# A change to a kernel

A Trainium2 kernel in raw Bass. Each change is traced through the code before it is run; then its result is given, and at the end why.

## The inputs

The reference program's inputs, by name, type and shape:

~~~text
L0_attn_u: float32 [4, 1024, 256]
L0_attn_in_proj_w: float32 [1288, 256]
L0_attn_conv_w: float32 [768, 1, 4]
L0_attn_conv_b: float32 [768]
L0_attn_dt_bias: float32 [8]
L0_attn_A_log: float32 [3, 8]
L0_attn_D: float32 [8]
L0_attn_norm_w: float32 [512]
L0_attn_out_proj_w: float32 [256, 512]
L0_ffn_gate_w: float32 [8, 256]
L0_ffn_gate_b: float32 [8]
L0_ffn_w1: float32 [8, 256, 352]
L0_ffn_b1: float32 [8, 352]
L0_ffn_w3: float32 [8, 256, 352]
L0_ffn_b3: float32 [8, 352]
L0_ffn_w2: float32 [8, 352, 256]
L0_ffn_b2: float32 [8, 256]
L0_ffn_sw1: float32 [256, 352]
L0_ffn_sb1: float32 [352]
L0_ffn_sw3: float32 [256, 352]
L0_ffn_sb3: float32 [352]
L0_ffn_sw2: float32 [352, 256]
L0_ffn_sb2: float32 [256]
~~~

## The kernel

This version passes the check below. Parts that the changes do not touch are left out, as marked.

~~~python
from contextlib import ExitStack
import concourse.bass as bass
from concourse import mybir
F32 = mybir.dt.float32
F32R = mybir.dt.float32r
I32 = mybir.dt.int32
ALU = mybir.AluOpType
ACT = mybir.ActivationFunctionType
AX = mybir.AxisListType
P = 128
PASSES = ((0, 0), (0, 1), (1, 0))
EPS = 1e-5
# ... lines 13 to 18 left out
def mixer(nc, uT, u, w_in, conv_w, conv_b, rows, norm_w, w_out, x1_dram, xg):
    D, TOK = uT.shape
    KT = D // P
    T = 512
    CH = T // P
    SEQ = 1024
    NBLK = TOK // T
    NSEQ = TOK // SEQ
    H, HD = 8, 64
    DI = H * HD
    CT = (DI + 2 * P) // P
# ... lines 30 to 34 left out
    assert SEQ == 2 * T and CH * H == 32
    with ExitStack() as ctx:
        def sb(name, shape, dt=F32):
            return ctx.enter_context(nc.sbuf_tensor(name, shape, dt))
        def bank(name, cols=512):
            return ctx.enter_context(nc.psum_tensor(name, [P, cols], F32))
        def sem(name):
            return ctx.enter_context(nc.semaphore(name))
        win = sb("win", [P, KT, COLS])
        win_hi = sb("win_hi", [P, KT, DTC], F32R)
        win_lo = sb("win_lo", [P, KT, DTC], F32R)
# ... lines 46 to 48 left out
        cw = sb("cw", [P, CT, TAPS])
        cb = sb("cb", [P, CT])
# ... lines 51 to 56 left out
        after = sb("after", [P, P])
        ones = sb("ones", [P, P])
        ident = sb("ident", [P, P])
# ... lines 60 to 62 left out
        ut = [sb(f"ut{i}", [P, KT, T]) for i in range(2)]
        u_hi = [sb(f"u_hi{i}", [P, KT, T], F32R) for i in range(2)]
        u_lo = [sb(f"u_lo{i}", [P, KT, T], F32R) for i in range(2)]
        pre = [sb(f"pre{i}", [P, CT, TAPS - 1 + T]) for i in range(2)]
        xbc = [sb(f"xbc{i}", [P, CT, T]) for i in range(2)]
# ... lines 68 to 97 left out
        own = sb("own", [P, (NBLK + 1) * CH, 2])
# ... lines 99 to 105 left out
        s_w = sem("s_w")
        ut_in = [sem(f"ut_in{i}") for i in range(2)]
# ... lines 108 to 117 left out
        uhi_done = sem("uhi_done")
# ... lines 119 to 160 left out
        uT_v = uT.rearrange("(k p) (b t) -> b p k t", p=P, t=T)
        u_v = u.rearrange("(b c p) d -> b p c d", p=P, c=CH)
        x1_v = x1_dram.rearrange("b (c p) d -> b p c d", p=P)
        own_rows = xg[0:TOK + T]
        xg_v = own_rows.rearrange("(b c p) d -> b p c d", p=P, c=CH)
        NW = 6
        ITEMS = [[["dt", 0], [1, 2]], [[3], [4]], [[5], ["cs"]], [["z0", "z1"], ["z2", "z3"]]]
        ORDER = [x for slot in ITEMS for half in slot for x in half]
        NI = len(ORDER)
        def after_chunk(j):
            return j + HEAD
        def after_block(n):
            return n + HEAD
        SP_OPS = 14
        def softplus(m, i=SP_OPS):
            return m * SP_OPS + i + 1
        def taps(m, tile, i=TAPS - 1):
            return (m * CT + tile) * (TAPS - 1) + i
# ... lines 179 to 189 stand in the diff
            empty = xg[TOK + T:].rearrange("(t h p) d -> h p t d", p=P, h=2)
            for h in range(2):
                sp.dma_start(empty[h], spare[:, h, :].unsqueeze(1).broadcast_to([P, empty.shape[2], D + 2])).then_inc(xg_set, 16)
            def step(s, par, last):
                n = s * 2 + par
                sp.wait_ge(x1_ready, after_block(n - 2))
                sp.dma_start(ur[par][:], u_v[n]).then_inc(ur_in[par], 16)
                if not last:
                    sp.wait_ge(ip_ps, (n + 1) * NI)
                    sp.dma_start(ut[par][:], uT_v[n + 2]).then_inc(ut_in[par], 16)
# ... lines 200 to 202 left out
            with sp.Fori(0, NSEQ - 1) as s:
# ... lines 204 to 207 left out
            sp.wait_ge(x1_ready, after_block(NBLK - 1))
            sp.dma_start(x1_v[NBLK], x1[1][:]).then_inc(x1_out, 16)
            sp.dma_start(xg_v[NBLK][:, :, 0:D], x1[1][:]).then_inc(x1_out, 16)
            sp.wait_ge(x1_out, 32 * (NBLK + 2))
            sp.wait_ge(xg_set, 48)
        @block.gpsimd
        def _(pool):
            for s_, start in ((steps_ready, 2), (xw_ready, 2), (xd_ready, 2), (y_ready, 2), (g_ready, 2),
                              (ulo_done, 2), (rms_ready, 1), (rs_ready, 1)):
                pool.sem_inc(s_, start)
            pool.sem_inc(x1_out, 32)
            pool.sem_inc(ur_in[1], 16)
            for t, value in ((upto, 1.0), (after, 1.0), (ident, 0.0), (ones, 1.0), (c_eps, EPS), (c_inv, 1.0 / DI),
# ... lines 221 to 224 left out
            pool.wait_ge(s_const, NSET)
            nc.gpsimd.affine_select(out=upto[:], in_=upto[:], compare_op=ALU.is_ge, fill=0.0, base=0,
                                    pattern=[[1, P]], channel_multiplier=-1).then_inc(s_const, 1)
            nc.gpsimd.affine_select(out=after[:], in_=after[:], compare_op=ALU.is_ge, fill=0.0, base=-1,
                                    pattern=[[-1, P]], channel_multiplier=1).then_inc(s_const, 1)
            nc.gpsimd.affine_select(out=ident[:], in_=ident[:], compare_op=ALU.not_equal, fill=1.0, base=0,
                                    pattern=[[-1, P]], channel_multiplier=1).then_inc(s_const, 1)
            nc.gpsimd.memset(spare[:], 0.0).then_inc(s_spare, 1)
            nc.gpsimd.memset(own[:, :, 1], 1.0).then_inc(s_spare, 1)
            nc.gpsimd.iota(own[:, :, 0:1].bitcast(I32), [[P, (NBLK + 1) * CH], [1, 1]], 0, 1).then_inc(s_spare, 1)
# ... lines 235 to 241 stand in the diff
                                        ALU.subtract).then_inc(ulo_done, 1)
            def make_steps(c, n, par, k):
                if k == 0:
                    pool.wait_ge(sp_chain, softplus(n))
                pool.wait_ge(seg_ps, after_chunk(c - 1))
                nc.gpsimd.tensor_tensor(
                    steps[:], upto[:].unsqueeze(1).broadcast_to([P, H, P]),
                    la[par][:, k * H:(k + 1) * H].unsqueeze(2).broadcast_to([P, H, P]), ALU.mult).then_inc(steps_ready, 1)
            def heads(t):
                return t[:].rearrange("p (h d) -> p h d", h=H)
# ... lines 252 to 294 left out
            with pool.Fori(0, NSEQ - 1) as s:
# ... lines 296 to 299 left out
            n = NBLK
            pool.wait_ge(ss_ready, after_chunk(n * CH - 1))
            nc.gpsimd.tensor_tensor(rms[:], ss[1][:], c_inv[:], ALU.mult).then_inc(rms_chain, 1)
            pool.wait_ge(rms_chain, n * 2 + 1)
            nc.gpsimd.tensor_tensor(rms[:], rms[:], c_eps[:], ALU.add).then_inc(rms_chain, 1)
            pool.wait_ge(rms_chain, n * 2 + 2)
            nc.gpsimd.tensor_tensor(rms[:], rms[:], c_mhalf[:], ALU.pow).then_inc(rms_ready, 1)
            norm_scale(n)
        @block.scalar
        def _(act):
# ... lines 310 to 324 stand in the diff
                act.wait_ge(ip_ps, m * NI + j + 1)
                if item == "dt":
                    act.wait_ge(sp_chain, softplus(m - 1))
                    nc.scalar.copy(v_raw[:], b[:, 0:CH * H]).then_inc(ip_ev, 1)
                elif item == "cs":
                    nc.scalar.activation(dec[par][:], b[:, 0:3 * CH * H].rearrange("p (a c) -> p a c", a=3),
                                         ACT.Exp).then_inc(ip_ev, 1)
                elif isinstance(item, str):
                    nc.scalar.activation(zs[par][:, int(item[1]), :], b[:], ACT.Silu).then_inc(ip_ev, 1)
                else:
                    if item == 0:
                        if not (isinstance(m, int) and m == 0):
                            act.wait_ge(yo_ps, after_chunk(m * CH - CH - 1))
                    nc.scalar.copy(pre[par][:, item, TAPS - 1:], b[:])
                    nc.scalar.activation(xbc[par][:, item, :], b[:], ACT.Identity, bias=cb[:, item:item + 1],
                                         scale=cw[:, item, TAPS - 1:TAPS]).then_inc(ip_ev, 1)
# ... lines 341 to 346 left out
            def silu(m, par):
                act.wait_ge(taps_done, taps(m, CT - 1))
# ... lines 349 to 353 left out
            def g_high(c):
                act.wait_ge(gt_ps, after_chunk(c))
                act.wait_ge(out_ps, after_chunk(c - 1))
                nc.scalar.copy(g_hi[:].rearrange("p a b -> p (a b)"), yo_bank[:]).then_inc(ghi_done, 1)
            def take_out(c, par, k):
                act.wait_ge(out_ps, after_chunk(c))
                nc.scalar.copy(x1[par][:, k, :], out_bank).then_inc(out_ev, 1)
            def step(s, par, last):
                n = s * 2 + par
                more = not (last and par == 1)
                for k in range(CH):
# ... lines 365 to 369 left out
                    nc.scalar.copy(xs[:], xt_bank[:]).then_inc(xs_ready, 1)
# ... lines 371 to 376 left out
                    for half in range(2):
                        if more:
                            for item in ITEMS[k][half]:
                                evacuate(n + 1, 1 - par, item)
                    if more and k == 1:
                        softplus_ln(n + 1)
                    if k == 2 and not last:
                        split_hi(n + 2, par, s + 1)
                    if k == 1:
                        act.wait_ge(x1_out, 32 * (n + 1))
# ... lines 387 to 399 stand in the diff
                step(s, 1, False)
            step(NSEQ - 1, 0, True)
            step(NSEQ - 1, 1, True)
            c = NBLK * CH
            square(c - 1, 1, CH - 1)
            g_high(c - 1)
            take_out(c - 1, 1, CH - 1)
        @block.vector
        def _(dve):
            for s_, start in ((cbm_ready, 2), (mt_ready, 2), (y1_done, 2), (t2_done, 2), (st_scaled, 2), (st_ready, 2),
                              (glo_done, 1), (dtw_ready, 2), (sp_chain, 1), (res_done, 1), (stat_done, 1), (mv_ready, 1), (x1_ready, 1)):
                dve.sem_inc(s_, start)
            dve.wait_ge(s_w, 16 * NW)
# ... lines 413 to 422 left out
            nc.vector.tensor_tensor(win_lo[:], win[:, :, 0:DTC], win_hi[:].bitcast(F32), ALU.subtract).then_inc(s_setup_v, 1)
            dve.wait_ge(s_setup_a, 3)
            nc.vector.tensor_tensor(wo_lo[:], wo[:], wo_hi[:].bitcast(F32), ALU.subtract).then_inc(s_setup_v, 1)
# ... lines 426 to 431 left out
            def convolve(s, m, par, tile):
                dve.wait_ge(ip_ev, m * NI + ORDER.index(tile) + 1)
                if par == 1:
                    nc.vector.tensor_copy(pre[1][:, tile, 0:TAPS - 1], pre[0][:, tile, T:T + TAPS - 1]).then_inc(halo_done, 1)
                    dve.wait_ge(halo_done, s * CT + tile + 1)
                for tap in range(TAPS - 1):
                    if tap:
                        dve.wait_ge(taps_done, taps(m, tile, tap))
                    nc.vector.scalar_tensor_tensor(out=xbc[par][:, tile, :], in0=pre[par][:, tile, tap:tap + T],
                                                   scalar=cw[:, tile, tap:tap + 1], in1=xbc[par][:, tile, :],
                                                   op0=ALU.mult, op1=ALU.add).then_inc(taps_done, 1)
            def softplus_a(m):
                dve.wait_ge(ip_ev, m * NI + ORDER.index("dt") + 1)
# ... lines 445 to 462 left out
            def softplus_c(m, par):
                dve.wait_ge(sp_ln, after_block(m))
                dve.wait_ge(sp_chain, softplus(m, 9))
                nc.vector.tensor_tensor(v_q[:], v_l[:], v_q[:], ALU.mult).then_inc(sp_chain, 1)
                dve.wait_ge(sp_chain, softplus(m, 10))
                nc.vector.tensor_tensor(v_q[:], v_q[:], v_p[:], ALU.add).then_inc(sp_chain, 1)
                dve.wait_ge(sp_chain, softplus(m, 11))
                nc.vector.scalar_tensor_tensor(out=dt[par][:], in0=v_dt[:], scalar=0.0, in1=v_q[:], op0=ALU.max,
                                               op1=ALU.add).then_inc(sp_chain, 1)
                dve.wait_ge(sp_chain, softplus(m, 12))
                nc.vector.tensor_tensor(by_chunk(la[par]), by_chunk(dt[par]), by_head(negA[:]), ALU.mult).then_inc(sp_chain, 1)
                dve.wait_ge(sp_chain, softplus(m, 13))
                nc.vector.tensor_scalar(la[par][:], la[par][:], LOG_ZERO, None, ALU.max).then_inc(sp_chain, 1)
            def end_weights(m, par):
                dve.wait_ge(ip_ev, m * NI + ORDER.index("cs") + 1)
                nc.vector.tensor_tensor(dtw[par][:], dt[par][:], dec[par][:, 1, :], ALU.mult).then_inc(dtw_ready, 1)
            def g_low(c):
                dve.wait_ge(ghi_done, after_chunk(c))
                nc.vector.tensor_tensor(g_lo[:].rearrange("p a b -> p (a b)"), yo_bank[:],
                                        g_hi[:].rearrange("p a b -> p (a b)").bitcast(F32), ALU.subtract).then_inc(glo_done, 1)
# ... lines 483 to 500 left out
            def normalise(n, par):
                q = 1 - par
                dve.wait_ge(rs_ready, after_block(n - 1))
                for k in range(CH):
                    ins = nc.vector.tensor_scalar(x1[q][:, k, :], x1[q][:, k, :], mv[:, k, 0:1], rs[:, k:k + 1],
                                                  ALU.subtract, ALU.mult)
# ... lines 507 to 511 left out
            def step(s, par, last):
# ... lines 513 to 515 left out
                for k in range(CH):
# ... lines 517 to 541 left out
                    if more:
# ... lines 543 to 546 left out
                        for half in range(2):
                            for item in ITEMS[k][half]:
                                if isinstance(item, int):
                                    convolve(s + par, m, 1 - par, item)
                        if k == 1:
                            softplus_c(m, 1 - par)
                        if k == 2:
                            end_weights(m, 1 - par)
                    if k == 1:
                        residual(s, n, par)
                    if k == 3:
# ... lines 558 to 566 stand in the diff
                step(s, 1, False)
            step(NSEQ - 1, 0, True)
            step(NSEQ - 1, 1, True)
            g_low(NBLK * CH - 1)
            residual(NSEQ, NBLK, 0)
            normalise(NBLK, 0)
        @block.tensor
        def _(pe):
            for s_, start in ((cb_ps, 2), (xt_ps, 2), (seg_ps, 2), (yo_ps, 2), (ds_ps, 2), (yd_ps, 2), (gt_ps, 1), (out_ps, 1)):
                pe.sem_inc(s_, start)
            pe.wait_ge(s_w, 16 * NW)
            pe.wait_ge(s_const, 17)
            pe.wait_ge(s_setup_v, 6)
            PASSES = ((0, 0), (0, 1), (1, 0))
            w_parts = (win_hi, win_lo)
            def project(m, par, item):
                j = ORDER.index(item)
                b = ip_bank[j % 2]
                u_parts = (u_hi[par], u_lo[par])
                if j == 0:
                    pe.wait_ge(ulo_done, after_block(m))
                if not (isinstance(m, int) and m == 0 and j < 2):
                    pe.wait_ge(ip_ev, m * NI + j - 1)
                if item == "dt":
                    for q in range(CH):
                        for k in range(KT):
                            ins = pe.matmul(b[:, q * H:(q + 1) * H], ut[par][:, k, q * P:(q + 1) * P],
                                            win[:, k, DTC:DTC + H], start=(k == 0), stop=(k == KT - 1))
                elif item == "cs":
# ... lines 596 to 598 left out
                else:
                    for k in range(KT):
                        for a, w in PASSES:
                            if isinstance(item, str):
                                q = int(item[1])
                                lhs, rhs = u_parts[a][:, k, q * P:(q + 1) * P], w_parts[w][:, k, 0:DI]
                            else:
                                lhs = w_parts[w][:, k, DI + item * P:DI + (item + 1) * P]
                                rhs = u_parts[a][:, k, :]
                            ins = pe.matmul(b[:], lhs, rhs, start=(k == 0 and a + w == 0), stop=(k == KT - 1 and a == 1))
                ins.then_inc(ip_ps, 1)
            def g_transposes(c):
                pe.wait_ge(g_ready, after_chunk(c))
                for q in range(OT):
                    ins = pe.transpose(yo_bank[:, q * P:(q + 1) * P], gb[:, q * P:(q + 1) * P], ident[:])
                ins.then_inc(gt_ps, 1)
            def out_project(c):
                for k in range(OT):
                    for a, w in PASSES:
# ... lines 618 to 620 left out
            def step(s, par, last):
                n = s * 2 + par
                more = not (last and par == 1)
                for k in range(CH):
# ... lines 625 to 630 left out
                    pe.transpose(cb_bank[:, P:2 * P], xbc[par][:, TB, tok], ident[:]).then_inc(cb_ps, 1)
                    pe.wait_ge(st_ready, after_chunk(c - 1))
                    for q in range(OT):
                        ins = pe.transpose(xt_bank[:, q * P:(q + 1) * P], xbc[par][:, q, tok], ident[:])
# ... lines 635 to 641 left out
                    if more:
                        for item in ITEMS[k][0]:
                            project(n + 1, 1 - par, item)
# ... lines 645 to 654 left out
                    if more:
                        for item in ITEMS[k][1]:
                            project(n + 1, 1 - par, item)
                    out_project(c - 1)
            for item in ORDER:
                project(0, 0, item)
            with pe.Fori(0, NSEQ - 1) as s:
# ... lines 662 to 665 left out
            c = NBLK * CH
# ... lines 667 to 669 left out
def route(nc, x1_dram, gate, rows, picks, wts, w1, w3, w2):
    slot_a, slot_b, w_a, w_b, eid, eid_f = picks
    D, E = gate.shape
    KT = D // P
# ... lines 674 to 676 left out
    TOK = (x1_dram.shape[0] - 1) * 512
    T = 512
    CH = T // P
    NBLK = TOK // T
    NC = TOK // P
    NS = TOK // TILE
    NR = routed_tiles(TOK, E)
# ... lines 684 to 688 left out
    with ExitStack() as ctx:
        def sb(name, shape, dt=F32):
            return ctx.enter_context(nc.sbuf_tensor(name, shape, dt))
        def sem(name):
            return ctx.enter_context(nc.semaphore(name))
        xk = [sb(f"xk{i}", [P, CH, D]) for i in range(XR)]
        gate_f = sb("gate_f", [P, KT, E])
        gate_hi = sb("gate_hi", [P, KT, E], F32R)
        gate_lo = sb("gate_lo", [P, KT, E], F32R)
        gate_b = sb("gate_b", [P, 48])
        ident = sb("r_ident", [P, P])
        lower = sb("r_lower", [P, P])
        ones = sb("r_ones", [P, P])
        before = sb("before", [P, E, E])
        fills = sb("fills", [P, MAXT])
        tile_ids = sb("tile_ids", [P, NR])
        mx, sm, rc, mn, sb_f, wt = (sb("r_" + n, [P, NC]) for n in ("mx", "sm", "rc", "mn", "sb", "wt"))
        sh, es, sc, bi, rank, sel, cum0, cum1, slot, m, in_a, in_b, prod = (
            sb("r_" + n, [P, NC, E]) for n in ("sh", "es", "sc", "bi", "rank", "sel", "cum0", "cum1", "slot", "m", "in_a", "in_b", "prod"))
        parts = sb("r_parts", [P, 8, KT * T // 2], F32R)
        x_hi, x_lo = ([parts[:, i + j:i + j + 2, :].rearrange("p a (k t) -> p (a k t)", k=1).rearrange("p (k t) -> p k t", k=KT)
# ... lines 710 to 727 stand in the diff
        order = [NE - 1] + list(range(NE - 1))
        def rows2(t, e):
            return t[:, e * HT:(e + 1) * HT, :]
        block = ctx.enter_context(nc.Block())
        @block.sync
        def _(sp):
            for dst, src in ((gate_f, gate.rearrange("(k p) e -> p k e", p=P)), (gate_b, rows.partition_broadcast(P))):
                sp.dma_start(dst[:], src).then_inc(s_w, 16)
            def load(b):
                sp.dma_start(xk[b % XR][:], x_v[b + 1]).then_inc(x_in[b % XR], 16)
            for b in range(NBLK):
# ... lines 739 to 747 left out
        def _(pool):
            for t, value in ((ident[:], 0.0), (lower[:], 1.0), (ones[:], 1.0), (before[:], 1.0), (eid[:, 0:NS], E), (eid_f[:, 0:NS], float(E))):
# ... lines 750 to 753 left out
            nc.gpsimd.affine_select(out=ident[:], in_=ident[:], compare_op=ALU.not_equal, fill=1.0, base=0,
# ... lines 755 to 757 left out
            nc.gpsimd.affine_select(out=before[:], in_=before[:], compare_op=ALU.is_ge, fill=0.0, base=-1,
                                    pattern=[[1, E], [-1, E]], channel_multiplier=0).then_inc(s_const, 1)
            for n, e in enumerate(order[:-SPLIT_V]):
                for i in range(2):
                    pool.wait_ge(w_high, 3 * n + i + 1)
                    nc.gpsimd.tensor_tensor(w13_lo[:, i, :, e, :], w13_lo[:, i, :, e, :].bitcast(F32),
                                            w13_hi[:, i, :, e, :].bitcast(F32), ALU.subtract).then_inc(w_low, 1)
                pool.wait_ge(w_high, 3 * n + 3)
                nc.gpsimd.tensor_tensor(rows2(w2_lo, e), rows2(w2_lo, e).bitcast(F32),
                                        rows2(w2_hi, e).bitcast(F32), ALU.subtract).then_inc(w_low, 1)
        @block.scalar
        def _(act):
            act.wait_ge(s_w, 32)
            nc.scalar.copy(gate_hi[:], gate_f[:]).then_inc(s_set_a, 1)
            act.sem_inc(hi_done, 2)
            def high(b, par):
                act.wait_ge(xt_ps, b + 1)
                act.wait_ge(rt_ps, b + 1)
# ... lines 776 to 784 stand in the diff
                act.wait_ge(w_in[e], 48)
                for i in range(2):
                    nc.scalar.copy(w13_hi[:, i, :, e, :], w13_lo[:, i, :, e, :].bitcast(F32)).then_inc(w_high, 1)
                nc.scalar.copy(rows2(w2_hi, e), rows2(w2_lo, e).bitcast(F32)).then_inc(w_high, 1)
        @block.vector
        def _(dve):
            dve.wait_ge(s_set_a, 1)
            nc.vector.tensor_tensor(gate_lo[:], gate_f[:], gate_hi[:].bitcast(F32), ALU.subtract).then_inc(s_set_v, 1)
            dve.sem_inc(lo_done, 2)
            def low(b, par):
                dve.wait_ge(hi_done, b + 3)
# ... lines 796 to 811 stand in the diff
            nc.vector.reciprocal(rc[:], sm[:]).then_inc(chain, 1)
            dve.wait_ge(chain, 4)
            nc.vector.tensor_tensor(sc[:], es[:], over_e(rc), ALU.mult).then_inc(chain, 1)
            dve.wait_ge(chain, 5)
            nc.vector.tensor_tensor(bi[:], sc[:], gate_b[:, 40:48].unsqueeze(1).broadcast_to([P, NC, E]), ALU.add).then_inc(chain, 1)
            dve.wait_ge(chain, 6)
            mine = bi[:].unsqueeze(3).broadcast_to([P, NC, E, E])
            other = bi[:].unsqueeze(2).broadcast_to([P, NC, E, E])
            nc.vector.tensor_tensor(above, other, mine, ALU.is_gt).then_inc(chain, 1)
            nc.vector.tensor_tensor(equal, other, mine, ALU.is_equal).then_inc(chain, 1)
            dve.wait_ge(chain, 8)
            nc.vector.tensor_tensor(equal, equal.bitcast(F32), before[:].unsqueeze(1).broadcast_to([P, NC, E, E]), ALU.mult).then_inc(chain, 1)
# ... lines 824 to 826 left out
            nc.vector.tensor_reduce(rank[:], above.bitcast(F32), AX.X, ALU.add).then_inc(chain, 1)
# ... lines 828 to 834 left out
            for i in range(5):
                a, b = cums[i % 2], cums[1 - i % 2]
                nc.vector.tensor_copy(b[:, 0:step], a[:, 0:step])
                nc.vector.tensor_tensor(b[:, step:], a[:, step:], a[:, 0:NC - step], ALU.add).then_inc(chain, 1)
# ... lines 839 to 841 left out
            assert step == NC
            nc.vector.tensor_tensor(full[:], cum[:, NC - 1].unsqueeze(2).broadcast_to([P, E, MAXT]),
                                    fills[:].unsqueeze(1).broadcast_to([P, E, MAXT]), ALU.is_gt).then_inc(chain, 1)
            nc.vector.tensor_tensor(free[:], cum[:], total, ALU.subtract).then_inc(chain, 1)
            dve.wait_ge(chain, 20)
            nc.vector.tensor_reduce(ntiles[:], full[:], AX.X, ALU.add).then_inc(chain, 1)
            nc.vector.tensor_tensor(prod[:], free[:], pos, ALU.add).then_inc(chain, 1)
            dve.wait_ge(chain, 22)
            nc.vector.tensor_tensor(base_p[:], ntiles[:].unsqueeze(1).broadcast_to([P, E, E]), before[:], ALU.mult).then_inc(chain, 1)
            dve.wait_ge(chain, 23)
            nc.vector.tensor_reduce(base[:], base_p[:], AX.X, ALU.add).then_inc(chain, 1)
            dve.wait_ge(chain, 24)
            nc.vector.scalar_tensor_tensor(out=slot[:], in0=base[:].unsqueeze(1).broadcast_to([P, NC, E]), scalar=float(TILE),
# ... lines 855 to 857 left out
            nc.vector.tensor_tensor(past[:], tile_ids[:].unsqueeze(2).broadcast_to([P, NR, E]),
                                    ends[:].unsqueeze(1).broadcast_to([P, NR, E]), ALU.is_ge).then_inc(chain, 1)
            nc.vector.scalar_tensor_tensor(out=m[:], in0=slot[:], scalar=BIG, in1=sel[:], op0=ALU.subtract, op1=ALU.mult).then_inc(chain, 1)
            dve.wait_ge(chain, 28)
            nc.vector.tensor_reduce(last[:], past[:], AX.X, ALU.add).then_inc(chain, 1)
            nc.vector.tensor_reduce(mn[:], m[:], AX.X, ALU.min).then_inc(chain, 1)
            dve.wait_ge(chain, 30)
            nc.vector.tensor_scalar(eid[:, NS:NS + NR], last[:], float(E - 1), None, ALU.min)
            nc.vector.tensor_scalar(eid_f[:, NS:NS + NR], last[:], float(E - 1), None, ALU.min).then_inc(chain, 1)
            nc.vector.tensor_scalar(slot_a[:], mn[:], BIG + TOK + T, None, ALU.add).then_inc(chain, 1)
            nc.vector.tensor_tensor(in_a[:], m[:], over_e(mn), ALU.is_equal).then_inc(chain, 1)
            dve.wait_ge(chain, 33)
            nc.vector.tensor_tensor(in_b[:], sel[:], in_a[:], ALU.subtract).then_inc(chain, 1)
            nc.vector.tensor_tensor(prod[:], sc[:], in_a[:], ALU.mult).then_inc(chain, 1)
            dve.wait_ge(chain, 35)
            nc.vector.tensor_reduce(w_a[:], prod[:], AX.X, ALU.add).then_inc(chain, 1)
# ... lines 874 to 876 left out
            nc.vector.tensor_reduce(sb_f[:], slot[:], AX.X, ALU.add).then_inc(chain, 1)
            dve.wait_ge(chain, 39)
            nc.vector.tensor_reduce(w_b[:], prod[:], AX.X, ALU.add).then_inc(chain, 1)
            nc.vector.tensor_scalar(slot_b[:], sb_f[:], float(TOK + T), None, ALU.add).then_inc(chain, 1)
            for n in range(NE - SPLIT_V, NE):
                e = order[n]
                for i in range(2):
                    dve.wait_ge(w_high, 3 * n + i + 1)
                    nc.vector.tensor_tensor(w13_lo[:, i, :, e, :], w13_lo[:, i, :, e, :].bitcast(F32),
                                            w13_hi[:, i, :, e, :].bitcast(F32), ALU.subtract).then_inc(w_low, 1)
                dve.wait_ge(w_high, 3 * n + 3)
                nc.vector.tensor_tensor(rows2(w2_lo, e), rows2(w2_lo, e).bitcast(F32),
# ... lines 889 to 894 stand in the diff
            x_parts, gate_parts = (x_hi, x_lo), (gate_hi, gate_lo)
            def transposes(s, j):
                b = s * XR + j
                pe.wait_ge(x_in[j % XR], (s + j // XR + 1) * 16)
                pe.wait_ge(lo_done, b + 1)
                for k in range(KT):
                    for c in range(CH):
                        ins = pe.transpose(xt_bank[j % 2][k][:, c * P:(c + 1) * P], xk[j % XR][:, c, k * P:(k + 1) * P], ident[:])
# ... lines 903 to 915 stand in the diff
                    transposes(s, j + 1)
                    logits(s * XR + j, j % 2)
            s = NBLK // XR - 1
            for j in range(XR):
                if j + 1 < XR:
                    transposes(s, j + 1)
                logits(s * XR + j, j % 2)
            pe.wait_ge(chain, 12)
            flat = sel[:].rearrange("p c e -> p (c e)")
            for i, mask in enumerate((lower, ones)):
                ins = pe.matmul(cnt_bank[:, i].rearrange("p c e -> p (c e)"), mask[:], flat, start=True, stop=True)
            ins.then_inc(cnt_ps, 1)
def experts(nc, wts, picks, xg, acc, biases):
    w13_hi, w13_lo, w2_hi, w2_lo = wts
    slot_a, slot_b, w_a, w_b, eid, eid_f = picks
    KT = w13_hi.shape[2]
# ... lines 932 to 934 left out
    D = w2_hi.shape[2]
    TOK = acc.shape[0] - 512
# ... lines 937 to 945 left out
    with ExitStack() as ctx:
        def sb(name, shape, dt=F32):
            return ctx.enter_context(nc.sbuf_tensor(name, shape, dt))
        def bank(name, cols=512):
            return ctx.enter_context(nc.psum_tensor(name, [P, cols], F32))
        def sem(name):
            return ctx.enter_context(nc.semaphore(name))
        ident = sb("ident2", [P, P])
        xin = [sb(f"xin{i}", [P, HV, D + 2]) for i in range(2)]
        x_hi = [sb(f"x_hi{i}", [P, KT, TILE], F32R) for i in range(2)]
        x_lo = [sb(f"x_lo{i}", [P, KT, TILE], F32R) for i in range(2)]
# ... lines 957 to 992 left out
        def pipeline(eng, prepare, hidden, close, turn):
# ... lines 994 to 997 left out
            with eng.Fori(0, NT // U) as s:
# ... lines 999 to 1013 left out
        block = ctx.enter_context(nc.Block())
        @block.sync
        def _(sp):
# ... lines 1017 to 1026 left out
            with sp.Fori(0, NSTEP - 1) as s:
# ... lines 1028 to 1034 left out
            with sp.Fori(NSTEP, NT // U) as s:
# ... lines 1036 to 1039 left out
        def _(pool):
            pool.sem_inc(gone, HEAD)
            for t, value in ((ident[:], 0.0), (is_hi[:], 1.0), (is_lo[:], 1.0), (bias_f, 0.0), (g[0][:], 0.0), (g[1][:], 0.0)):
# ... lines 1043 to 1045 left out
            nc.gpsimd.affine_select(out=ident[:], in_=ident[:], compare_op=ALU.not_equal, fill=1.0, base=0,
# ... lines 1047 to 1051 left out
            def row_load(s):
                pool.dma_start(xrow[:], xg[bass.ds(s * SG * P + 512, SG * P), :].rearrange("(c p) d -> p c d", p=P)).then_inc(row_in, 16)
            def settle(t):
                pool.wait_ge(added, 16 * HV * (t + 1))
                pool.sem_inc(gone, 1)
            def add(t, j):
# ... lines 1058 to 1060 left out
                pool.sem_inc(passed, 1)
                for h in range(HV):
                    nc.gpsimd.indirect_dma_start(acc, bass.IndirectOffsetOnAxis(dest[j][:, h:h + 1], 0), y_sb[j % 2][:, h, :], None,
                                                 compute_op=ALU.add).then_inc(added, 16)
            def scatter(idx):
                for c in range(SG):
                    nc.gpsimd.indirect_dma_start(xg, bass.IndirectOffsetOnAxis(idx[:, c:c + 1], 0), xrow[:, c, :], None).then_inc(scattered, 16)
            def put(dst, src, s):
                return nc.gpsimd.tensor_copy(dst, src[:, bass.ds(s * SG, SG)])
            pool.wait_ge(s_split, 3)
            def scatter_step(s, first=False, last=False):
                pool.wait_ge(row_in, (s + 1) * 16)
                pool.sem_inc(passed, 1)
# ... lines 1074 to 1077 left out
                pool.sem_inc(passed, 1)
# ... lines 1079 to 1082 left out
                pool.sem_inc(passed, 1)
                put(xrow[:, :, D + 1], w_b, s).then_inc(set_done, 3)
                pool.wait_ge(set_done, 6 * s + 6)
                pool.sem_inc(passed, 1)
# ... lines 1087 to 1097 left out
            with pool.Fori(1, NSTEP - 1) as s:
                scatter_step(s)
            scatter_step(NSTEP - 1, last=True)
            with pool.Fori(NSTEP, NT // U) as s:
# ... lines 1102 to 1107 left out
        def _(act):
            for s_, start in ((xhi_done, HEAD), (h1_out, HEAD * HV), (silu_done, HEAD * HV), (hi_done, HEAD), (y_ready, HEAD)):
                act.sem_inc(s_, start)
            act.wait_ge(s_bias, 32)
            nc.scalar.copy(bias[:], bias_f).then_inc(s_split, 1)
            def x_high(s, j):
# ... lines 1114 to 1116 left out
                nc.scalar.copy(x_hi[j % 2][:], xt_bank[:].rearrange("p (k t) -> p k t", k=KT)).then_inc(xhi_done, 1)
            def silu(s, j):
                t = s * U + j
                for h in range(HV):
                    act.wait_ge(h1_ps, part(t, h))
                    act.wait_ge(ht_ps, after(t - 2))
                    nc.scalar.copy(g[j % 2][:, h, 0:HD], h_bank[h][0][:, 0:HD]).then_inc(h1_out, 1)
# ... lines 1124 to 1133 left out
            def high(s, j):
                t = s * U + j
                act.wait_ge(ht_ps, after(t))
                act.wait_ge(y_ps, after(t - 1))
                nc.scalar.copy(h_hi[:], ht_bank[:, 0:HT * TILE].rearrange("p (i t) -> p i t", i=HT)).then_inc(hi_done, 1)
            pipeline(act, x_high, silu, weigh, high)
        @block.vector
        def _(dve):
            for s_, start in ((xlo_done, HEAD), (g_done, HEAD * HV), (lo_done, HEAD)):
                dve.sem_inc(s_, start)
            dve.wait_ge(s_const, NCONST)
            dve.wait_ge(s_split, 1)
            nc.vector.tensor_tensor(bias_f, bias_f, bias[:].bitcast(F32), ALU.subtract).then_inc(s_split, 1)
# ... lines 1147 to 1152 left out
            def x_low(s, j):
                t = s * U + j
                dve.wait_ge(xhi_done, after(t))
                nc.vector.tensor_tensor(x_lo[j % 2][:], xt_bank[:].rearrange("p (k t) -> p k t", k=KT),
                                        x_hi[j % 2][:].bitcast(F32), ALU.subtract)
# ... lines 1158 to 1160 left out
                nc.vector.tensor_scalar(pick[j % U][:], eid_f[:, bass.ds(t, 1)].broadcast_to([P, P]), row_no[:, 0:1], None,
# ... lines 1162 to 1168 left out
            def low(s, j):
                t = s * U + j
                dve.wait_ge(hi_done, after(t))
                nc.vector.tensor_tensor(h_lo[:], ht_bank[:, 0:HT * TILE].rearrange("p (i t) -> p i t", i=HT),
                                        h_hi[:].bitcast(F32), ALU.subtract).then_inc(lo_done, 1)
            pipeline(dve, x_low, gated, lambda s, j: None, low)
        @block.tensor
        def _(pe):
            for s_, start in ((xt_ps, HEAD), (h1_ps, HEAD * HV), (h_ps, HEAD * HV), (y_ps, HEAD), (ht_ps, HEAD)):
                pe.sem_inc(s_, start)
            pe.wait_ge(s_const, NCONST)
            pe.wait_ge(s_split, 3)
            x_parts, h_parts = (x_hi, x_lo), (h_hi, h_lo)
            w13_parts, w2_parts = (w13_hi, w13_lo), (w2_hi, w2_lo)
            def expert_of(t):
                return pe.value_load(eid[0:1, bass.ds(t, 1)], min_val=0, max_val=NE - 1)
            def transposes(s, j):
# ... lines 1186 to 1188 left out
                for k in range(KT):
                    for h in range(HV):
                        ins = pe.transpose(xt_bank[:, k * TILE + h * P:k * TILE + (h + 1) * P], xin[j % 2][:, h, k * P:(k + 1) * P], ident[:])
                ins.then_inc(xt_ps, 1)
            def hidden(s, j):
# ... lines 1194 to 1196 left out
                for h in range(HV):
                    pe.wait_ge(g_done, part(t - 1, h))
                    pe.wait_ge(s_const, NCONST)
                    for n in range(2):
                        pe.matmul(h_bank[h][n][:, 0:HD], pick[j % U][:], bias[:, n * HD:(n + 1) * HD], start=True, stop=False)
                        for k in range(KT):
                            for a, w in PASSES:
                                ins = pe.matmul(h_bank[h][n][:, 0:HD], x_parts[a][j % 2][:, k, h * P:(h + 1) * P],
                                                w13_parts[w][:, n, k, bass.ds(e, 1), :].rearrange("p o c -> p (o c)"),
                                                start=False, stop=(k == KT - 1 and a == 1))
# ... lines 1207 to 1209 left out
            def turn(s, j):
                t = s * U + j
                pe.wait_ge(lo_done, after(t - 1))
                for h in range(HV):
                    pe.wait_ge(silu_done, part(t, h))
                    for i in range(HT):
                        ins = pe.transpose(ht_bank[:, i * TILE + h * P:i * TILE + (h + 1) * P], g[j % 2][:, h, i * P:(i + 1) * P], ident[:])
                ins.then_inc(ht_ps, 1)
            def down(s, j):
# ... lines 1219 to 1223 left out
                for h in range(HV):
                    pe.matmul(y_bank[:, h * D:(h + 1) * D], pick[j % U][:], bias[:, 2 * HD:2 * HD + D], start=True, stop=False)
                    for i in range(HT):
                        for a, w in PASSES:
                            ins = pe.matmul(y_bank[:, h * D:(h + 1) * D], h_parts[a][:, i, h * P:(h + 1) * P],
                                            w2_parts[w][:, bass.ds(e * HT + i, 1), :].rearrange("p o d -> p (o d)"),
# ... lines 1230 to 1232 left out
def finish(nc, acc, out):
    D = out.shape[1]
    T = 512
    CH = T // P
    NBLK = out.shape[0] // T
    with ExitStack() as ctx:
        def sb(name, shape):
            return ctx.enter_context(nc.sbuf_tensor(name, shape, F32))
        def sem(name):
            return ctx.enter_context(nc.semaphore(name))
        r = [sb(f"r{i}", [P, CH, D]) for i in range(NBLK)]
        stat = [sb(f"f_stat{i}", [P, CH, 6]) for i in range(NBLK)]
        mv = [sb(f"f_mv{i}", [P, CH, 2]) for i in range(NBLK)]
        rs = [sb(f"f_rs{i}", [P, CH]) for i in range(NBLK)]
        nb = [sb(f"f_nb{i}", [P, CH]) for i in range(NBLK)]
# ... lines 1248 to 1250 left out
        loaded = [sem(f"f_in{i}") for i in range(NBLK)]
# ... lines 1252 to 1255 left out
        block = ctx.enter_context(nc.Block())
        @block.sync
        def _(sp):
            for b in range(NBLK):
                sp.dma_start(r[b][:], acc_v[b]).then_inc(loaded[b], 16)
            for b in range(NBLK):
# ... lines 1262 to 1264 left out
            sp.wait_ge(stored, NBLK * 16)
        @block.gpsimd
        def _(pool):
# ... lines 1268 to 1271 left out
            for b in range(NBLK):
# ... lines 1273 to 1279 left out
                nc.gpsimd.tensor_tensor(nb[b][:], c_zero[:], nb[b][:], ALU.subtract).then_inc(rs_chain, 1)
        @block.vector
        def _(dve):
# ... lines 1283 to 1291 left out
            def scale(b):
                dve.wait_ge(rs_chain, 4 * b + 4)
                for k in range(CH // 2):
                    ins = nc.vector.tensor_scalar(r[b][:, k, :], r[b][:, k, :], mv[b][:, k, 0:1], rs[b][:, k:k + 1], ALU.subtract, ALU.mult)
                ins.then_inc(done_v, 1)
            for b in range(NBLK):
# ... lines 1298 to 1300 left out
            scale(NBLK - 1)
        @block.scalar
        def _(act):
            for b in range(NBLK):
# ... lines 1305 to 1308 left out
def build(nc, a, out):
# ... lines 1310 to 1318 left out
    with ExitStack() as ctx:
        picks = [ctx.enter_context(nc.sbuf_tensor(n, [P, k], dt)) for n, k, dt in (
            ("slot_a", tok // P, I32), ("slot_b", tok // P, I32), ("w_a", tok // P, F32), ("w_b", tok // P, F32), ("eid", nt, I32), ("eid_f", nt, F32))]
        wts = [ctx.enter_context(nc.sbuf_tensor(n, s, F32R)) for n, s in (
# ... lines 1323 to 1327 left out
def _layout(inputs):
# ... lines 1329 to 1331 left out
    D = u.shape[1]
    H = g["f_sw1"].shape[1]
    HP = (H + P - 1) // P * P
    a = {
        "uT": u.T, "u": u, "w_in": g["in_proj_w"].T,
        "conv_w": g["conv_w"][:, 0, :].reshape(-1, P, 4).transpose(1, 0, 2), "conv_b": g["conv_b"].reshape(-1, P).T,
        "rows": np.concatenate([g["A_log"].ravel(), g["dt_bias"], g["D"], g["f_gate_b"]]),
        "norm_w": g["norm_w"].reshape(-1, P).T, "w_out": g["out_proj_w"].T,
# ... lines 1340 to 1348 left out
    a["f_gate"] = g["f_gate_w"].T
# ... lines 1350 to 1362 left out
~~~

## The check

Each version is built for the chip and then run in the instruction-level simulator with its race detector on. The run must end, and the outputs must be finite and agree with the reference within bounds. A version can fail by a data race, a semaphore race, a deadlock, NaN or inf, wrong values, a read of memory that it has not written, or a refusal by the build. The simulator fills memory that was never written with NaN and refuses most reads of bytes that still belong to an earlier tile.

## Change 1, to the kernel above

~~~diff
--- before.py
+++ after.py
@@ -179,11 +179,11 @@
         block = ctx.enter_context(nc.Block())
         @block.sync
         def _(sp):
+            sp.dma_start(ut[0][:], uT_v[0]).then_inc(ut_in[0], 16)
             for dst, src in ((win, w_in.rearrange("(k p) c -> p k c", p=P)), (wo, w_out.rearrange("(k p) c -> p k c", p=P)),
                              (cw, conv_w), (nw, norm_w), (cb, conv_b)):
                 sp.dma_start(dst[:], src).then_inc(s_w, 16)
             sp.dma_start(rowb[:], rows.partition_broadcast(P)).then_inc(s_w, 16)
-            sp.dma_start(ut[0][:], uT_v[0]).then_inc(ut_in[0], 16)
             sp.dma_start(ut[1][:], uT_v[1]).then_inc(ut_in[1], 16)
             sp.wait_ge(s_spare, 4)
             sp.dma_start(own_rows.rearrange("(c p) d -> p c d", p=P)[:, :, D:D + 2], own[:]).then_inc(xg_set, 16)
@@ -235,7 +235,6 @@
             pool.wait_ge(s_spare, 3)
             nc.gpsimd.iota(spare[:, :, D:D + 1].bitcast(I32), [[P, 2], [1, 1]], 0, 1).then_inc(s_spare, 1)
             pool.wait_ge(s_const, NSET + 3)
-            pool.wait_ge(s_w, 16 * NW)
             def split_lo(n, par):
                 pool.wait_ge(uhi_done, after_block(n))
                 nc.gpsimd.tensor_tensor(u_lo[par][:], ut[par][:], u_hi[par][:].bitcast(F32),
@@ -310,15 +309,17 @@
             for s_, start in ((ss_ready, 1), (ghi_done, 1), (out_ev, 1), (xs_ready, 2), (exp_done, 2),
                               (uhi_done, 2), (silu_done, 2), (dec_ready, 2), (sp_exp, 2), (sp_ln, 2)):
                 act.sem_inc(s_, start)
+            def split_hi(n, par, i):
+                act.wait_ge(ut_in[par], 16 * (i + 1))
+                nc.scalar.copy(u_hi[par][:], ut[par][:]).then_inc(uhi_done, 1)
+            split_hi(0, 0, 0)
             act.wait_ge(s_w, 16 * NW)
             nc.scalar.activation(expA[:], rowb[:, 0:24].rearrange("p (a h) -> p a h", a=3), ACT.Exp).then_inc(s_setup_a, 1)
             nc.scalar.copy(win_hi[:], win[:, :, 0:DTC]).then_inc(s_setup_a, 1)
             act.wait_ge(s_setup_v, 1)
             nc.scalar.copy(wo_hi[:], wo[:]).then_inc(s_setup_a, 1)
             act.wait_ge(s_const, 17)
-            def split_hi(n, par, i):
-                act.wait_ge(ut_in[par], 16 * (i + 1))
-                nc.scalar.copy(u_hi[par][:], ut[par][:]).then_inc(uhi_done, 1)
+            split_hi(1, 1, 0)
             def evacuate(m, par, item):
                 j = ORDER.index(item)
                 b = ip_bank[j % 2]
@@ -387,13 +388,12 @@
                     take_out(c - 1, *before)
                 if more:
                     silu(n + 1, 1 - par)
-            split_hi(0, 0, 0)
-            split_hi(1, 1, 0)
-            for item in ORDER[:NI]:
-                if item == "cs":
+            for item in ORDER:
+                evacuate(0, 0, item)
+                if item == "dt":
                     softplus_exp(0)
+                if item == 1:
                     softplus_ln(0)
-                evacuate(0, 0, item)
             silu(0, 0)
             with act.Fori(0, NSEQ - 1) as s:
                 step(s, 0, False)
@@ -558,9 +558,11 @@
                         normalise(n, par)
             softplus_a(0)
             softplus_b(0)
-            for tile in range(CT):
+            convolve(0, 0, 0, 0)
+            convolve(0, 0, 0, 1)
+            softplus_c(0, 0)
+            for tile in range(2, CT):
                 convolve(0, 0, 0, tile)
-            softplus_c(0, 0)
             end_weights(0, 0)
             with dve.Fori(0, NSEQ - 1) as s:
                 step(s, 0, False)
@@ -710,18 +712,22 @@
                        for j in (0, 2)] for i in (0, 4))
         above, equal = (parts[:, i:i + 4, :].rearrange("p a (c e f) -> p (a c) e f", e=E, f=E) for i in (0, 4))
         full = sb("full", [P, E, MAXT])
+        lt = sb("lt", [E, T])
+        lg = m
         ntiles, base, ends = (sb("r_" + n, [P, E]) for n in ("ntiles", "base", "ends"))
         base_p = sb("base_p", [P, E, E])
         last = sb("last", [P, NR])
         past = sb("past", [P, NR, E])
         xt_bank = [[ctx.enter_context(nc.psum_tensor(f"r_xt{i}{k}", [P, T], F32)) for k in range(KT)] for i in range(2)]
-        lg_bank = ctx.enter_context(nc.psum_tensor("lg_bank", [P, NC, E], F32))
+        lt_bank = ctx.enter_context(nc.psum_tensor("lt_bank", [E, T], F32))
+        lg_bank = ctx.enter_context(nc.psum_tensor("lg_bank", [P, 2, CH, E], F32))
         cnt_bank = ctx.enter_context(nc.psum_tensor("cnt_bank", [P, 2, NC, E], F32))
         s_w, s_const, s_set_a, s_set_v = sem("r_w"), sem("r_const"), sem("r_set_a"), sem("r_set_v")
         x_in = [sem(f"r_x_in{i}") for i in range(XR)]
         xt_ps, hi_done, lo_done, rt_ps = sem("r_xt_ps"), sem("r_hi"), sem("r_lo"), sem("r_ps")
         w_in = [sem(f"w_in{i}") for i in range(NE)]
         w_high, w_low = sem("w_high"), sem("w_low")
+        lt_out, lg_ps, lg_set = sem("lt_out"), sem("lg_ps"), sem("lg_set")
         chain, exp_done, cnt_ps = sem("r_chain"), sem("r_exp"), sem("cnt_ps")
         NCONST = 11
         x_v = x1_dram.rearrange("b (c p) d -> b p c d", p=P)
@@ -776,9 +782,20 @@
                 for k in range(KT):
                     ins = nc.scalar.copy(x_hi[par][:, k, :], xt_bank[par][k][:])
                 ins.then_inc(hi_done, 1)
-            with act.Fori(0, NBLK // 2) as s:
-                high(s * 2, 0)
+            def take_logits(b):
+                act.wait_ge(rt_ps, b + 3)
+                act.wait_ge(lg_ps, b + 1)
+                nc.scalar.copy(lt[:], lt_bank[:]).then_inc(lt_out, 1)
+            act.sem_inc(lt_out, 1)
+            high(0, 0)
+            with act.Fori(0, NBLK // 2 - 1) as s:
                 high(s * 2 + 1, 1)
+                take_logits(s * 2)
+                high(s * 2 + 2, 0)
+                take_logits(s * 2 + 1)
+            high(NBLK - 1, 1)
+            take_logits(NBLK - 2)
+            take_logits(NBLK - 1)
             act.wait_ge(chain, 2)
             nc.scalar.activation(es[:], sh[:], ACT.Exp).then_inc(exp_done, 1)
             for e in order:
@@ -796,16 +813,26 @@
                 for k in range(KT):
                     ins = nc.vector.tensor_tensor(x_lo[par][:, k, :], xt_bank[par][k][:], x_hi[par][:, k, :].bitcast(F32), ALU.subtract)
                 ins.then_inc(lo_done, 1)
-            with dve.Fori(0, NBLK // 2) as s:
-                low(s * 2, 0)
+            def take(b, par):
+                dve.wait_ge(lg_ps, b + 2)
+                nc.vector.tensor_copy(lg[:, bass.ds(b * CH, CH), :], lg_bank[:, par]).then_inc(lg_set, 1)
+            dve.sem_inc(lg_set, 2)
+            low(0, 0)
+            with dve.Fori(0, NBLK // 2 - 1) as s:
                 low(s * 2 + 1, 1)
+                take(s * 2, 0)
+                low(s * 2 + 2, 0)
+                take(s * 2 + 1, 1)
+            low(NBLK - 1, 1)
+            take(NBLK - 2, 0)
+            take(NBLK - 1, 1)
             def over_e(t):
                 return t[:].unsqueeze(2).broadcast_to([P, NC, E])
-            dve.wait_ge(rt_ps, NBLK + 2)
+            dve.wait_ge(lg_set, NBLK + 2)
             dve.wait_ge(s_const, NCONST)
-            nc.vector.tensor_reduce(mx[:], lg_bank[:], AX.X, ALU.max).then_inc(chain, 1)
+            nc.vector.tensor_reduce(mx[:], lg[:], AX.X, ALU.max).then_inc(chain, 1)
             dve.wait_ge(chain, 1)
-            nc.vector.tensor_tensor(sh[:], lg_bank[:], over_e(mx), ALU.subtract).then_inc(chain, 1)
+            nc.vector.tensor_tensor(sh[:], lg[:], over_e(mx), ALU.subtract).then_inc(chain, 1)
             dve.wait_ge(exp_done, 1)
             nc.vector.tensor_reduce(sm[:], es[:], AX.X, ALU.add).then_inc(chain, 1)
             dve.wait_ge(chain, 3)
@@ -889,6 +916,7 @@
                                         rows2(w2_hi, e).bitcast(F32), ALU.subtract).then_inc(w_low, 1)
         @block.tensor
         def _(pe):
+            pe.sem_inc(lg_ps, 1)
             pe.sem_inc(rt_ps, 2)
             pe.wait_ge(s_const, NCONST)
             pe.wait_ge(s_set_v, 1)
@@ -903,13 +931,17 @@
                 ins.then_inc(xt_ps, 1)
             def logits(b, par):
                 pe.wait_ge(lo_done, b + 3)
+                pe.wait_ge(lt_out, b + 1)
+                for k in range(KT):
+                    for a, w in PASSES:
+                        ins = pe.matmul(lt_bank[:], gate_parts[w][:, k, :], x_parts[a][par][:, k, :],
+                                        start=(k == 0 and a + w == 0), stop=(k == KT - 1 and a == 1))
+                ins.then_inc(rt_ps, 1)
+                pe.wait_ge(lt_out, b + 2)
+                pe.wait_ge(lg_set, b + 2)
                 for c in range(CH):
-                    for k in range(KT):
-                        for a, w in PASSES:
-                            ins = pe.matmul(lg_bank[:, bass.ds(b * CH + c, 1), :].rearrange("p o e -> p (o e)"),
-                                            x_parts[a][par][:, k, c * P:(c + 1) * P], gate_parts[w][:, k, :],
-                                            start=(k == 0 and a + w == 0), stop=(k == KT - 1 and a == 1))
-                ins.then_inc(rt_ps, 1)
+                    ins = pe.transpose(lg_bank[:, par, c, :], lt[:, c * P:(c + 1) * P], ident[0:E, 0:E])
+                ins.then_inc(lg_ps, 1)
             transposes(0, 0)
             with pe.Fori(0, NBLK // XR - 1) as s:
                 for j in range(XR):
~~~

### Trace

**Step 1. Hunks.**
- H1: SP issues the `ut[0]` load first; semaphore `ut_in[0]`.
- H2: Pool loses `wait_ge(s_w, 16 * NW)` before `split_lo`.
- H3: ACT runs `split_hi(0,0,0)` before its `s_w` wait and `split_hi(1,1,0)` after `s_const`.
- H4: ACT prologue: `softplus_exp(0)` after "dt", `softplus_ln(0)` after item 1.
- H5: DVE prologue: `softplus_c(0,0)` after tile 1.
- H6: route gains `lt` [E,512], `lg = m`, `lt_bank`, a smaller `lg_bank`, and semaphores `lt_out`, `lg_ps`, `lg_set`.
- H7: ACT loop is peeled, with `take_logits`.
- H8: DVE loop is peeled, with `take`; softmax reads `lg`.
- H9: PE adds `sem_inc(lg_ps, 1)`.
- H10: `logits` computes gateᵀ·x into `lt_bank`, then four transposes into `lg_bank`.

**Step 2. H1 and H3.** Does `split_hi(0)` read landed data? It waits `ut_in[0] >= 16`, the full count of one DMA, on that slot's own semaphore. It writes `u_hi[0]`, first read by Pool after `uhi_done >= after_block(0)`. ACT starts `uhi_done` at 2 and the copy makes 3. The prologue `after_block(0)` must be 3 for a start of 2, so HEAD is 3. `split_hi(1)` makes 4. The order of increments is 0 then 1, as before.

**Step 3. H2.** Which Pool reads relied on `s_w`? `split_lo` reads `ut` and `u_hi`; `ut[0]` is ordered by DMA, `ut_in`, ACT copy, `uhi_done`. `make_steps` waits `sp_chain >= softplus(n)`, which DVE produces after its own `s_w` wait. The final rms work uses memset constants and `ss`. Lines 252 to 294 are left out; a `rowb` or `nw` read there cannot be checked, though everything behind `sp_chain` is covered.

**Step 4. H4, H5 as a cycle question.** ORDER is dt,0,1,2,3,4,5,cs,z0..z3, NI = 12. ACT evacuates dt (`ip_ev` = 1) and enters `softplus_exp(0)`. DVE's `softplus_a(0)` waits `ip_ev >= 1`, met. DVE's `softplus_b` sits between the Exp and Ln, so ACT's Exp needs only part a. ACT then evacuates 0 and 1 (`ip_ev` = 3); PE needs `ip_ev >= j-1`, so items 0 and 1 are already available. `softplus_ln(0)` needs DVE's part b, which precedes the convolutions in DVE order. DVE convolves tile 0 (`ip_ev >= 2`) and tile 1 (`>= 3`), both issued on ACT before Ln. `softplus_c` waits `sp_ln`, already on its way. Tile 2 needs `ip_ev >= 4`, after Ln. No cycle appears. Bodies at 341 to 346 and 445 to 462 are left out.

**Step 5. Counts and earlier reads in H5.** `taps_done` still rises in tile order, `sp_chain` in a, b, c order, so `softplus(0,9)` = 10 keeps its meaning. Is `negA` ready when `softplus_c` reads it? The chain goes through `ip_ev` dt, from PE, which waited `s_setup_v >= 6` after DVE's setup. `end_weights` still waits for cs and follows `softplus_c`; its `dt[0]` read is a same-engine read, and cs on PE needs `la`, whose wait is in left-out lines 596 to 598. The old code had the same two writers ahead of it, and `ip_ev` for cs is later than both in the product chain if that wait exists.

**Step 6. H10 operands.** Stationary `gate_parts[w][:, k, :]` is [128, 8], moving `x_parts` is [128, 512], output [8, 512] fp32 = 2048 B, one bank: within the limit of one bank per matmul that the Trainium skill gives in "PSUM — Partial Sum Buffer". Start falls at k=0, (0,0); stop at the last k, (1,0). The same three products are summed. Each transpose takes `lt[:, c*128:+128]` = [8,128] with an 8×8 identity, giving [128,8]. All fp32, identity ready by `NCONST`. Token c*128+p lands in row p, column block c, matching `lg[:, b*CH + c, :]`.

**Step 7. PSUM and SBUF room.** Five doublings ending at `step == NC` give NC = 32, TOK = 4096, NBLK = 8. `y_bank` with two D-wide halves in 512 columns suggests D = 256, KT = 2: 4 + lt + lg + cnt = 7 banks of 8. `lg_bank` shrinks from 1024 B to 256 B. If the allocator packed without padding, cnt's second half (1024 B) would start at 1280 and cross a bank; whether it pads is not shown. `lt` adds 2 KiB per partition; the total cannot be formed.

**Step 8. Handshake, first trips.** Starts: `rt_ps` 2, `lg_ps` 1, `lt_out` 1, `lg_set` 2, `lo_done` 2, `hi_done` 2.
PE: T0, T1 (`lo_done >= 2`), L0. L0 needs `lo_done >= 3`: `high(0)`, `low(0)`. `lt_out >= 1` met; matmuls make `rt_ps` 3. PE then stalls for `lt_out >= 2`. ACT's `high(1)` needs `xt_ps >= 2`; T1 was issued before L0, so met. `take_logits(0)` needs `rt_ps >= 3`, `lg_ps >= 1`; makes `lt_out` 2. PE needs `lg_set >= 2`, met; transposes make `lg_ps` 2.
T2 needs `lo_done >= 3`. L1 needs `lo_done >= 4` from `low(1)`, ahead of `take(0)`. `rt_ps` 4. ACT `high(2)` has T2 done and `rt_ps >= 3`; `take_logits(1)` needs `lg_ps >= 2`; `lt_out` 3. PE wants `lg_set >= 3`: `take(0)` waits `lg_ps >= 2`, met.

**Step 9. Middle and last.** b = 4: T5 before L4; `rt_ps` 7, ACT `high(5)` then `take_logits(4)` (`rt_ps >= 7`, `lg_ps >= 5` from L3), `lt_out` 6 = b+2. `lg_set >= 6` is `take(3)`. Last: ACT loop ends with high(6), take 5; then high(7), take 6, take 7. `take_logits(7)` needs `rt_ps >= 10` and `lg_ps >= 8`. DVE's last take needs `lg_ps >= 9`; `lg_set` = 10 = NBLK+2. All close.

**Step 10. Overwrites and collisions.** `lt_bank` for b is rewritten only after `lt_out >= b+1`, the copy of b-1. `lt` is rewritten after `lg_ps >= b+1`, transposes of b-1. Could DVE read one half of `lg_bank` while PE writes the other half of that bank? The wait is `lg_set >= b+2`, i.e. `take(b-1)` complete, stronger than a two-slot wait (b+1), so PE never touches the bank during a read. `x_hi[par]` is rewritten after `rt_ps >= b+1`, the matmuls of b-2, and those are the last readers, as the transposes read `lt`. `low` inherits that through `hi_done`.

**Step 11. `lg = m` and the aliases in `parts`.** `m` is next written after chain 24 onward, past both `lg` readers. All of [32, E] is written by eight takes of four. `above` overwrites `parts` after `take(7)`, hence after every PE read. DVE's wait on `lg_set` orders its own writes before `tensor_reduce`.

**Step 12. Weighing.** No printed line yields a fault. The riskiest new access is PE's transpose into the `lg_bank` shared by both parities, closed by `pe.wait_ge(lg_set, b + 2)`. Residual doubt lies in bank packing of `cnt_bank`, SBUF room, and hidden Pool reads after the dropped `s_w` wait. The forecast is a pass.

Verdict before the run: it passes the check (chance of passing: 84 in 100).

### Result

The version passed the check.

## Why change 1 passed

A near version failed with a data race:

~~~text
PsumBankConflict: PSUM bank conflict (core 0): PE WRITE(lg_bank) and the earlier DVE READ(lg_bank) both use PSUM bank 5, partitions 0-31, and nothing orders them: the earlier instruction is DVE instruction #713 and engine PE is only synchronized with DVE instructions through #712.
Prior Instruction I-3454 : DVE TensorCopy out=[dt.float32@r_m_set:R[DVE_tmp_3461][[256, 128], [1, 32]]] in=[dt.float32@lg_bank_set:[[64, 128], [1, 32]]]  update:S[lg_set]++1
[cut]
~~~

From that version to this one:

~~~diff
--- before.py
+++ after.py
@@ -939,5 +939,5 @@
                 ins.then_inc(rt_ps, 1)
                 pe.wait_ge(lt_out, b + 2)
-                pe.wait_ge(lg_set, b + 1)
+                pe.wait_ge(lg_set, b + 2)
                 for c in range(CH):
                     ins = pe.transpose(lg_bank[:, par, c, :], lt[:, c * P:(c + 1) * P], ident[0:E, 0:E])
~~~

The tightest place is `lg_bank`. Both parities lie in one PSUM bank: `[P, 2, CH, E]` is 256 bytes per partition. PE's transposes for block b write one half while DVE's `take(b-1)` may still read the other. The parity index separates the bytes, not the bank.

`lg_set` starts at 2 (`dve.sem_inc(lg_set, 2)`) and each `take` adds 1. PE's `pe.wait_ge(lg_set, b + 2)` therefore holds block b until `take(b-1)` has completed: block 1 needs 3, which `take(0)` supplies. In the other direction, `take(b)` waits `lg_ps >= b + 2`, and with a start of 1 that is the completion of block b's transposes.

The near version waited `b + 1`. Block 1 then needed only 2, the starting value, and in general block b waited only for `take(b-2)`. That protects the same half but not the bank. The message names this pair: PE's write and DVE's earlier TensorCopy read of `lg_bank` "both use PSUM bank 5", with PE synchronized only through DVE #712 while the read is #713. Which block this was is not printed.

The deciding rule is in the Trainium skill's "PSUM — Partial Sum Buffer": two engines must not access the same bank and quadrant at once, even at disjoint columns. The message applies it too.

On a chip. No chip run of this version is shown, and a pass in the simulator leaves that open.

The trace in hindsight. The forecast was right. Step 10 decided it: it asked whether PE could write one half while DVE read the other, and closed the question with `lg_set >= b+2`, noting that `b+1` would be only a two-slot wait. The near run shows that difference.

Steps 3, 4 and 5 rested in part on left-out lines, and step 7 left bank packing and SBUF room open. The pass settles, for the build and the simulator, that the version fits, that no deadlock arises and that no race was reported after the dropped `s_w` wait. The message puts `lg_bank` in bank 5, which agrees with step 7's count of four `xt_bank` tensors and `lt_bank` ahead of it.

To carry over. When a PSUM tensor is double-buffered inside one bank, with both halves in the same quadrants, count the writer's wait against the reader of the immediately preceding block, since a wait that frees only the same half leaves the two engines meeting in the same bank and quadrant.
